# A change to a kernel

A Trainium2 kernel in raw Bass. Each change is traced through the code before it is run; then its result is given, and at the end why.

## The inputs

From the reference program:

~~~python
kernel_name = 'mk_adj_preln_d2_adj_r2_8e2663'
~~~

The reference program's inputs, by name, type and shape:

~~~text
x: float32 [128, 128, 128]
adj: float32 [128, 128]
L0_gnn_W1: float32 [128, 128]
L0_gnn_b1: float32 [128]
L0_gnn_W2: float32 [128, 128]
L0_gnn_b2: float32 [128]
L1_gnn_Wg0: float32 [128, 128]
L1_gnn_bg0: float32 [128]
L1_gnn_Wg1: float32 [128, 128]
L1_gnn_bg1: float32 [128]
L1_gnn_Wih: float32 [4, 512, 128]
L1_gnn_Whh: float32 [4, 512, 128]
L1_gnn_bih: float32 [4, 512]
L1_gnn_bhh: float32 [4, 512]
~~~

## The kernel

This version passes the check below. Parts that the changes do not touch are left out, as marked.

~~~python
from contextlib import ExitStack
import concourse.bass as bass
from concourse import mybir
F32 = mybir.dt.float32
F16 = mybir.dt.float16
I32 = mybir.dt.int32
ALU = mybir.AluOpType
ACT = mybir.ActivationFunctionType
AX_X = mybir.AxisListType.X
N = 128
NB = 128
CB = 4
CW = CB * N
GROUP = 4
GROUPS = NB // (CB * GROUP)
SKIPS = 4
GATES = 4
EPS = 1e-5
LOAD_PARTS = 8
STEPS = N - 2
LN_PER_STEP = 2
PLAIN_STEPS = STEPS - NB // LN_PER_STEP
SHIFTS = 16
LOCAL_PASSES = 2
PASSES = 1 + LOCAL_PASSES
HALF = N // 2
REFINEMENTS = 3
CLOSE = 2e-6
DEFLATED = 3.4e-7
BIG = 1e18
TINY = 1e-30
GATE_BLOCK = (0, 2, 1, 3)
GATE_FUNC = (ACT.Sigmoid, ACT.Tanh, ACT.Sigmoid, ACT.Sigmoid)
I_, G_, F_, O_ = range(4)
LSTM_BATCHES = {1: 4, 2: 8, 3: 8, 4: 16}
LO_SCALE = 2048.0
WEIGHT_TOP = 2.0 ** 14
EXPONENT_BITS = 0x7F800000
SPLIT_BLOCKS = 2 * (SKIPS - 1) * GATES
SPLIT = SPLIT_BLOCKS * N
def gates_of(step):
    return [I_, G_, F_, O_] if step > 0 else [I_, G_, O_]
def lstm_plan():
    plan, units, gates, prods = {}, 0, 0, 0
    for p in range(1, SKIPS + 1):
        iters = NB // LSTM_BATCHES[p] // 2
        per_gates = 2 * sum(len(gates_of(s)) for s in range(p))
        per_prods = 2 * (p - 1)
        plan[p] = dict(iters=iters, units0=units, gates0=gates, prods0=prods,
                       units=2 * p, gates=per_gates, prods=per_prods)
        units += iters * 2 * p
        gates += iters * per_gates
        prods += iters * per_prods
    return plan, units
PLAN, UNITS = lstm_plan()
def unit_offsets(stream, step):
    gates = sum(2 * len(gates_of(s)) for s in range(step)) + stream * len(gates_of(step))
    prods = 2 * (step - 1) + stream if step > 0 else 0
    return 2 * step + stream, gates, prods
def build_program(nc, x, adj, W1, b1, W2, b2, Wg0, bg0, Wg1, bg1, Wih, Whh, bih, bhh, out):
    with ExitStack() as ctx:
        def sb(name, shape):
            return ctx.enter_context(nc.sbuf_tensor(name, shape, F32))
        def sem(name):
            return ctx.enter_context(nc.semaphore(name))
        X = sb("X", [N, NB * N])
        H = sb("H", [N, NB * N])
        gate_weights = sb("gate_weights", [N, GATES * N])
        split_weights = ctx.enter_context(nc.sbuf_tensor("split_weights", [N, 3 * SPLIT], F16))
        w_hi, w_lo, w_hi_small = (split_weights[:, i * SPLIT:(i + 1) * SPLIT] for i in range(3))
        ident16 = ctx.enter_context(nc.sbuf_tensor("ident16", [N, 2 * N], F16))
# ... lines 72 to 76 left out
        U = sb("U", [N, N])
        U_T = sb("U_T", [N, N])
# ... lines 79 to 98 left out
        def tile(width=N):
            taken[0] += width
            assert taken[0] <= 12 * CW
            return work[:, taken[0] - width:taken[0]]
# ... lines 103 to 109 left out
        Y, Y_T, LU, E = tile(), tile(), tile(), tile()
        pivots_v = pivots.rearrange("p (k s) -> p k s", s=SHIFTS)
        def slot(i):
            return work[:, i * CW:(i + 1) * CW]
        ln_slot = [slot(j) for j in range(GROUP)]
        slot_a = [slot(GROUP + j) for j in range(GROUP)]
        slot_b = [slot(2 * GROUP + j) for j in range(GROUP)]
        gate_slot = [[slot(6 * a + g) for g in range(4)] for a in range(2)]
        c_slot = [slot(6 * a + 4) for a in range(2)]
        h_slot = [slot(6 * a + 5).bitcast(F16) for a in range(2)]
# ... lines 120 to 122 left out
        Hv = H16.rearrange("p (b k t) -> p b k t", k=2, t=N)
        staged_weights = H[:, 0:2 * SKIPS * GATES * N].rearrange("p (m c) -> p m c", c=N)
        used_blocks = [m for m in range(2 * SKIPS * GATES) if not SKIPS * GATES <= m < SKIPS * GATES + GATES]
        N_BLOCKS = len(used_blocks)
        scaled_weights = H[:, NB * N - SPLIT:]
        squares = H[:, 2 * SKIPS * GATES * N:2 * SKIPS * GATES * N + SPLIT]
        bank = [ctx.enter_context(nc.psum_tensor(f"bank{i}", [N, 512], F32)) for i in range(8)]
        p_x, p_row, p_prod, p_q = (bank[i][:, 0:N] for i in range(4))
# ... lines 131 to 159 left out
        g1_psum, g1_ready, mix_psum, state_ready = sem("g1_psum"), sem("g1_ready"), sem("mix_psum"), sem("state_ready")
        gate_psum, gate_ready, c_ready, tanh_ready = sem("gate_psum"), sem("gate_ready"), sem("c_ready"), sem("tanh_ready")
        h_ready, cell_prod, product_ready, hi_ready = sem("h_ready"), sem("cell_prod"), sem("product_ready"), sem("hi_ready")
        squares_ready, w_max_ready, w_max_row, w_max2_ready = sem("squares_ready"), sem("w_max_ready"), sem("w_max_row"), sem("w_max2_ready")
        w_root_ready, w_scale_ready, weights_scaled, weights_split = sem("w_root_ready"), sem("w_scale_ready"), sem("weights_scaled"), sem("weights_split")
        h_turned, result_ready = sem("h_turned"), sem("result_ready")
        GATES_AHEAD, H_AHEAD, STATES_AHEAD, X1_AHEAD = 8, 2, GROUP, GROUP
        def rows4(a):
            return a.rearrange("p (b d) -> p b d", d=N)
        def windows(p, b0, step, part):
            return Hv[:, bass.ds(b0, LSTM_BATCHES[p]), part, step:step + p * (N // p - 1) + 1:p]
        def unit(t, p):
            nb, nw = LSTM_BATCHES[p], N // p
            return t[:, 0:nb * nw].rearrange("p (b w) -> p b w", w=nw)
# ... lines 174 to 194 left out
        WEIGHT_LOADS = 16 * 12
        @block.gpsimd
        def _(gp):
# ... lines 198 to 215 left out
            pool.tensor_copy(ident16[:, 0:N], ident[:, 0:N]).then_inc(consts, 1)
            pool.tensor_scalar(ident16[:, N:2 * N], ident[:, 0:N], 1.0 / LO_SCALE, None, ALU.mult).then_inc(consts, 1)
            gp.wait_ge(weights_loaded, WEIGHT_LOADS)
            half, first, per = SPLIT // 2, GATES * N, SKIPS * GATES * N
            for i in range(2):
                w = H[:, i * per + first:(i + 1) * per]
# ... lines 222 to 225 left out
            pool.tensor_tensor(w_lo, scaled_weights, w_hi, ALU.subtract).then_inc(weights_split, 1)
            pool.tensor_scalar(w_hi_small, w_hi, 1.0 / LO_SCALE, None, ALU.mult).then_inc(weights_split, 1)
            gp.wait_ge(ln1_done, NB)
            gp.wait_ge(vectors_ready, 1)
# ... lines 230 to 236 left out
        def _(act):
            A_ = nc.scalar
            act.wait_ge(degree_ready, 1)
            A_.activation(small[:, 4:5], small[:, 3:4], ACT.Sqrt).then_inc(degree_root, 1)
            act.wait_ge(consts, 10)
            A_.copy(e_next, ident[:, 1:2]).then_inc(e_next_ready, 1)
            with act.Fori(0, STEPS) as k:
                act.wait_ge(x_col_ready, k + 1)
                A_.activation(x_diag, ident[:, 0:N], ACT.Copy, scale=x_col).then_inc(x_diag_ready, 1)
                A_.copy(e_now, ident[:, bass.ds(k + 1, 1)]).then_inc(columns_ready, 1)
                A_.copy(below_now, below[:, bass.ds(k + 1, 1)]).then_inc(columns_ready, 1)
                act.wait_ge(prod_ready, k + 1)
                A_.activation(small[:, 10:11], p_norm2, ACT.Sqrt, bias=tiny_col).then_inc(norm_ready, 1)
                act.wait_ge(next_row_psum, k + 1)
                A_.copy(next_row, p_row).then_inc(next_row_ready, 1)
                A_.copy(e_next, ident[:, bass.ds(k + 2, 1)]).then_inc(e_next_ready, 1)
            def ln_std():
                A_.activation(ln_var[:, :], ln_var[:, :], ACT.Sqrt, bias=eps_col, scale=1.0 / N).then_inc(ln_std_ready, 1)
            act.wait_ge(ln_var_ready, 1)
            ln_std()
            act.wait_ge(w_max2_ready, 1)
            A_.activation(w_root, w_max2, ACT.Sqrt).then_inc(w_root_ready, 1)
            act.wait_ge(w_scale_ready, 1)
            for m in range(N_BLOCKS // 4):
                act.wait_ge(blocks_turned, 4 * (m + 1))
                if m == 0:
                    A_.copy(gate_weights[:, :], bank[4][:, :]).then_inc(blocks_copied, 1)
                else:
                    A_.activation(scaled_weights[:, (m - 1) * 512:m * 512], bank[4 + m % 4][:, :], ACT.Copy,
                                  scale=w_scale).then_inc(blocks_copied, 1)
            act.wait_ge(blocks_copied, N_BLOCKS // 4)
            A_.copy(sign_tmp[:, 58:59], w_root).then_inc(weights_scaled, SPLIT_BLOCKS // 4)
            act.wait_ge(weights_split, 2)
            act.wait_ge(ln_scales, 2)
            with act.Fori(0, NB) as b:
                A_.activation(H[:, bass.ds(b * N, N)], X[:, bass.ds(b * N, N)], ACT.Relu,
                              bias=ln_shift[:, bass.ds(b, 1)], scale=ln_scale[:, bass.ds(b, 1)]).then_inc(ln1_done, 1)
            act.wait_ge(y_norm2, 1)
            A_.activation(small[:, 31:32], small[:, 30:31], ACT.Sqrt).then_inc(y_norm, 1)
            A_.copy(sign_tmp[:, 63:64], small[:, 30:31]).then_inc(gate_ready, GATES_AHEAD)
            A_.copy(sign_tmp[:, 62:63], small[:, 30:31]).then_inc(state_ready, STATES_AHEAD)
            A_.copy(sign_tmp[:, 61:62], small[:, 30:31]).then_inc(x1_ready, X1_AHEAD)
            act.wait_ge(vectors_ready, 1)
            with act.Fori(0, GROUPS) as g:
                for j in range(GROUP):
                    act.wait_ge(agg_psum, g * GROUP + (j + 1))
                    A_.copy(slot_a[j], bank[j][:, :]).then_inc(agg_ready, 1)
                for j in range(GROUP):
                    act.wait_ge(hidden_psum, g * GROUP + (j + 1))
                    A_.activation(slot_b[j], bank[4 + j][:, :], ACT.Relu, bias=b1_col).then_inc(hidden_ready, 1)
            act.wait_ge(ln_var_ready, 2)
            ln_std()
            act.wait_ge(ln_scales, 4)
            def normalise(g, j):
                for b in range(CB):
                    at = g * (GROUP * CB) + (j * CB + b)
                    last = A_.activation(ln_slot[j][:, b * N:(b + 1) * N], X[:, bass.ds(at * N, N)], ACT.Relu,
                                         bias=ln_shift[:, bass.ds(at, 1)], scale=ln_scale[:, bass.ds(at, 1)])
                last.then_inc(ln2_ready, 1)
            def second_layer(g, more):
                for j in range(GROUP):
                    act.wait_ge(g0_biased, g * GROUP + (j + 1))
                    A_.activation(slot_b[j], slot_b[j], ACT.Relu).then_inc(g0_ready, 1)
                if more:
                    for j in range(GROUP):
                        act.wait_ge(z_psum, g * GROUP + (j + 1))
                        normalise(g + 1, j)
                for j in range(GROUP):
                    act.wait_ge(mix_psum, g * GROUP + (j + 1))
                    A_.activation(H[:, bass.ds(g * (GROUP * CW) + j * CW, CW)], bank[4 + j][:, :], ACT.Relu).then_inc(state_ready, 1)
            for j in range(GROUP):
                normalise(0, j)
            with act.Fori(0, GROUPS - 1) as g:
                second_layer(g, True)
            second_layer(GROUPS - 1, False)
            A_.activation(sign_tmp[:, 51:52], small[:, 30:31], ACT.Sigmoid)
            for p in range(1, SKIPS + 1):
                L = PLAN[p]
                with act.Fori(0, L['iters']) as it:
                    def gates(a, s):
                        u, g, _ = unit_offsets(a, s)
                        act.wait_ge(h_ready, it * L['units'] + (L['units0'] + u - 1 + H_AHEAD))
                        for n, gi in enumerate(gates_of(s)):
                            act.wait_ge(gate_psum, it * L['gates'] + (L['gates0'] + g + n + 1))
                            c = (p - 1) * GATES + GATE_BLOCK[gi]
                            A_.activation(unit(gate_slot[a][gi], p), unit(bank[4 * a + gi], p), GATE_FUNC[gi],
                                          bias=bias_cols[:, c:c + 1],
                                          scale=1.0 if p == 1 else w_descale).then_inc(gate_ready, 1)
                    def tanh_c(a, s):
                        u, _, _ = unit_offsets(a, s)
                        act.wait_ge(c_ready, it * L['units'] + (L['units0'] + u + 1))
                        A_.activation(unit(gate_slot[a][G_], p), unit(c_slot[a], p), ACT.Tanh).then_inc(tanh_ready, 1)
                    for s in range(p):
                        for a in range(2):
                            gates(a, s)
                            tanh_c(a, s)
        @block.tensor
        def _(pe):
            T = nc.tensor
            def mm(dst, lhsT, rhs, **kw):
                return T.matmul(dst, lhsT, rhs, start=kw.get("start", True), stop=kw.get("stop", True))
            pe.wait_ge(small_loaded, 16)
            pe.wait_ge(consts, 10)
            mm(bank[0][:, 0:1], adj_s[:, :], ones[:, 0:1]).then_inc(degree_psum, 1)
            pe.wait_ge(inv_root_ready, 1)
            mm(p_row, small[:, 6:7].to_broadcast([N, N]), ident[:, 0:N]).then_inc(inv_root_row, 1)
            pe.wait_ge(half_lap_ready, 1)
            T.transpose(p_x, B, ident[:, 0:N]).then_inc(half_lap_T, 1)
            with pe.Fori(0, STEPS) as k:
                pe.wait_ge(e_next_ready, k + 1)
                pe.wait_ge(x_col_ready, k + 1)
                mm(p_alpha, x_col.to_broadcast([N, N]), e_next).then_inc(alpha_psum, 1)
                pe.wait_ge(a_ready, k + 1)
                mm(bank[2][:, 0:N + 1], x_col.to_broadcast([N, N]), AX).then_inc(prod_ready, 1)
                mm(p_row, e_next.to_broadcast([N, N]), A).then_inc(next_row_psum, 1)
                pe.wait_ge(x_diag_ready, k + 1)
                mm(p_x, ones[:, :], x_diag).then_inc(x_row_ready, 1)
                pe.wait_ge(v_ready, k + 1)
                pe.wait_ge(q_ready, k + 1)
                mm(p_q, small[:, 14:15].to_broadcast([N, N]), Q_T).then_inc(vq_ready, 1)
            pe.wait_ge(tri_ready, 2)
            mm(p_x, ones[:, :], x_diag).then_inc(tri_rows, 1)
            mm(p_row, ones[:, :], Z).then_inc(tri_rows, 1)
            pe.wait_ge(w_max_ready, 1)
            mm(p_q, w_max.to_broadcast([N, N]), ident[:, 0:N]).then_inc(w_max_row, 1)
            pe.wait_ge(setup_dve, 1)
            T.transpose(bank[4][:, 0:20], bias_rows[:, :], ident[0:20, 0:20]).then_inc(setup_pe, 1)
            T.transpose(bank[5][:, 0:N], adj_s[:, :], ident[:, 0:N]).then_inc(setup_pe, 1)
            pe.wait_ge(setup_dve, 2)
            mm(bank[6][:, 0:N], b2_col.to_broadcast([N, N]), ident[:, 0:N]).then_inc(setup_pe, 1)
            mm(bank[7][:, 0:N], bg1_col.to_broadcast([N, N]), ident[:, 0:N]).then_inc(setup_pe, 1)
            pe.wait_ge(setup_dve, 3)
            mm(bank[4][:, 0:N], ones[:, :], adj_T[:, :]).then_inc(setup_pe, 1)
            pe.wait_ge(setup_dve, 6)
            for m in range(N_BLOCKS):
                if m >= 16:
                    pe.wait_ge(blocks_copied, m // 4 - 3)
# ... lines 374 to 390 left out
                mm(p_q, small[:, 3:4].to_broadcast([N, N]), ident[:, 0:N]).then_inc(lam_row, 1)
                pe.wait_ge(e_ready, r + 1)
                mm(p_x, U_T[:, :], E).then_inc(correction_psum, 1)
                mm(p_row, E, U_T[:, :]).then_inc(correction_psum, 1)
            pe.wait_ge(signed_ready, 1)
            T.transpose(p_x, U_T[:, :], ident[:, 0:N]).then_inc(signed_turned, 1)
            def per_batch(dst, src, rhs):
                for b in range(CB):
                    last = mm(dst[:, b * N:(b + 1) * N], src[:, b * N:(b + 1) * N], rhs)
                return last
            pe.wait_ge(vectors_ready, 1)
            with pe.Fori(0, GROUPS) as g:
                def nth(j):
                    return g * GROUP + (j + 1)
                for j in range(GROUP):
                    pe.wait_ge(ln_slot_ready, nth(j))
                    per_batch(bank[j], ln_slot[j], U[:, :]).then_inc(agg_psum, 1)
                for j in range(GROUP):
                    pe.wait_ge(agg_ready, nth(j))
                    pe.wait_ge(x1_ready, g * GROUP + (j + 1 - GROUP + X1_AHEAD))
                    mm(bank[4 + j][:, :], w1[:, :], slot_a[j]).then_inc(hidden_psum, 1)
                for j in range(GROUP):
                    pe.wait_ge(hidden_ready, nth(j))
                    per_batch(bank[j], slot_b[j], w2[:, :]).then_inc(mlp_psum, 1)
                for j in range(GROUP):
                    pe.wait_ge(mlp_ready, nth(j))
                    mm(bank[4 + j][:, :], U_T[:, :], slot_a[j]).then_inc(back_psum, 1)
            with pe.Fori(0, GROUPS) as g:
                def nth(j):
                    return g * GROUP + (j + 1)
                for j in range(GROUP):
                    pe.wait_ge(ln2_ready, nth(j))
                    per_batch(bank[j], ln_slot[j], adj_T[:, :]).then_inc(z_psum, 1)
                for j in range(GROUP):
                    pe.wait_ge(z_ready, nth(j))
                    pe.wait_ge(state_ready, g * GROUP + (j + 1 - GROUP + STATES_AHEAD))
                    mm(bank[4 + j][:, :], wg0[:, :], slot_a[j]).then_inc(g0_psum, 1)
                for j in range(GROUP):
                    pe.wait_ge(g0_ready, nth(j))
                    per_batch(bank[j], slot_b[j], wg1[:, :]).then_inc(g1_psum, 1)
                for j in range(GROUP):
                    pe.wait_ge(g1_ready, nth(j))
                    per_batch(bank[4 + j], slot_a[j], adj_T[:, :]).then_inc(mix_psum, 1)
            def high_passes(dst, m, hi, first):
                mm(dst, w_lo[:, m * N:(m + 1) * N], hi, start=first, stop=False)
                return mm(dst, w_hi[:, m * N:(m + 1) * N], hi, start=False, stop=False)
            def low_pass(dst, m, lo, last):
                return mm(dst, w_hi_small[:, m * N:(m + 1) * N], lo, start=False, stop=last)
            pe.wait_ge(weights_split, 3)
            pe.wait_ge(consts, 12)
            pe.wait_ge(state_ready, GROUPS * GROUP + STATES_AHEAD)
            for p in range(1, SKIPS + 1):
                L, nb = PLAN[p], LSTM_BATCHES[p]
                pe.wait_ge(h_ready, L['units0'] + H_AHEAD)
                with pe.Fori(0, L['iters']) as it:
                    for s in range(p):
                        for a in range(2):
                            u, g, _ = unit_offsets(a, s)
                            if s > 0:
                                read = unit_offsets(a, s - 1)[1] + len(gates_of(s - 1))
                            else:
                                read = -len(gates_of(p - 1)) if a == 0 else 0
                            pe.wait_ge(gate_ready, it * L['gates'] + (L['gates0'] + GATES_AHEAD + read))
                            for gi in gates_of(s):
                                dst = unit(bank[4 * a + gi], p)
                                if p == 1:
                                    w_in = gate_weights[:, GATE_BLOCK[gi] * N:(GATE_BLOCK[gi] + 1) * N]
                                    mm(dst, w_in, rows4(H[:, bass.ds(it * (2 * CW) + a * CW, CW)])).then_inc(gate_psum, 1)
                                else:
                                    m = (p - 2) * GATES + GATE_BLOCK[gi]
                                    x_hi, x_lo = (windows(p, it * (2 * nb) + a * nb, s, k) for k in range(2))
                                    high_passes(dst, m, x_hi, True)
                                    ins = low_pass(dst, m, x_lo, s == 0)
                                    if s == 0:
                                        ins.then_inc(gate_psum, 1)
                            if s == 0:
                                continue
                            h_hi, h_lo = (unit(h_slot[a][:, k * CW:(k + 1) * CW], p) for k in range(2))
                            pe.wait_ge(hi_ready, it * L['units'] + (L['units0'] + u - 1))
                            for n, gi in enumerate(gates_of(s)):
                                dst = unit(bank[4 * a + gi], p)
                                m = (p - 2) * GATES + GATE_BLOCK[gi] + SPLIT_BLOCKS // 2
                                high_passes(dst, m, h_hi, False)
                                if n == 0:
                                    pe.wait_ge(h_ready, it * L['units'] + (L['units0'] + u - 1 + H_AHEAD))
                                low_pass(dst, m, h_lo, True).then_inc(gate_psum, 1)
            def turn_back(c, j, read):
                if read is not None:
                    pe.wait_ge(result_ready, read)
                for b in range(CB):
                    at = c * (2 * CB) + (j * CB + b)
                    dst = bank[j][:, b * N:(b + 1) * N]
                    mm(dst, H16[:, bass.ds(at * (2 * N), N)], ident16[:, 0:N], stop=False)
                    last = mm(dst, H16[:, bass.ds(at * (2 * N) + N, N)], ident16[:, N:2 * N], start=False)
                last.then_inc(h_turned, 1)
            pe.wait_ge(h_ready, UNITS + H_AHEAD)
            for j in range(2):
                turn_back(0, j, None)
            with pe.Fori(1, NB // CB // 2) as c:
                for j in range(2):
                    turn_back(c, j, c * 2 + (j - 1))
        @block.vector
        def _(dve):
            V = nc.vector
            done = [0]
            def then(ins):
                done[0] += 1
                ins.then_inc(dve_step, 1)
                dve.wait_ge(dve_step, done[0])
            def c(i):
                return small[:, i:i + 1]
            def stt(dst, in0, scalar, in1, op0, op1):
                return V.scalar_tensor_tensor(dst, in0, scalar, in1, op0, op1)
            def diagonal(dst, src):
                return V.tensor_tensor_reduce(scratch, src, ident[:, 0:N], 1.0, 0.0, ALU.mult, ALU.add, dst)
            dve.wait_ge(small_loaded, 16)
            dve.wait_ge(consts, 10)
            dve.wait_ge(degree_psum, 1)
            then(V.tensor_reduce(c(0), adj_s[:, :], AX_X, ALU.add))
            then(diagonal(c(1), adj_s[:, :]))
            then(V.tensor_tensor(c(2), c(0), c(1), ALU.subtract))
            then(V.tensor_tensor(c(0), c(2), bank[0][:, 0:1], ALU.add))
            then(V.tensor_scalar(c(1), c(0), 0.0, None, ALU.is_gt))
            then(stt(c(2), c(1), -1.0, c(0), ALU.mult, ALU.add))
            V.tensor_scalar(c(3), c(2), 1.0, None, ALU.add).then_inc(degree_ready, 1)
            dve.wait_ge(degree_root, 1)
            then(V.reciprocal(c(5), c(4)))
            then(V.tensor_tensor(c(7), c(5), c(5), ALU.mult))
            then(stt(c(8), c(7), -0.5, c(3), ALU.mult, ALU.mult))
            then(stt(c(9), c(8), 1.5, c(5), ALU.add, ALU.mult))
            V.tensor_tensor(c(6), c(9), c(1), ALU.mult).then_inc(inv_root_ready, 1)
            then(stt(scratch, ident[:, 0:N], c(0), adj_s[:, :], ALU.mult, ALU.subtract))
            dve.wait_ge(inv_root_row, 1)
            then(V.tensor_tensor(Z, scratch, p_row, ALU.mult))
            dve.wait_ge(inv_root_ready, 1)
            V.tensor_scalar(B, Z, c(6), 0.5, ALU.mult, ALU.mult).then_inc(half_lap_ready, 1)
            dve.wait_ge(half_lap_T, 1)
            dve.wait_ge(half_lap_ready, 1)
            then(V.tensor_tensor(lap, B, p_x, ALU.add))
            V.memset(c(31), 0.0).then_inc(h_ready, H_AHEAD)
            V.tensor_copy(A, lap).then_inc(a_ready, 1)
            V.tensor_tensor(x_col, lap[:, 0:1], below[:, 0:1], ALU.mult).then_inc(x_col_ready, 1)
            V.tensor_copy(Q_T, ident[:, 0:N]).then_inc(q_ready, 1)
            before, OPS = done[0], 12
            sgn, neg_abs, sigma, nonzero, v_col = c(11), c(12), c(10), c(13), c(14)
            alpha, beta, nden, rden, ntau, tv_col, bv = c(15), c(16), c(17), c(18), c(19), c(20), c(21)
            next_v, next_b = c(8), c(9)
            def reflect(k, with_stats):
                step = [0]
                def ops(ins):
                    step[0] += 1
                    ins.then_inc(dve_step, 1)
                def after(n):
                    dve.wait_ge(dve_step, k * OPS + (before + n))
                if with_stats:
                    for i in range(LN_PER_STEP):
                        b = k * LN_PER_STEP + (i - PLAIN_STEPS * LN_PER_STEP)
                        V.bn_stats(ln_stats[:, bass.ds(b * 6, 6)], X[:, bass.ds(b * N, N)])
                dve.wait_ge(alpha_psum, k + 1)
                V.tensor_copy(alpha, p_alpha).then_inc(alpha_ready, 1)
                dve.wait_ge(alpha_ready, k + 1)
                ops(stt(neg_abs, alpha, -1.0, alpha, ALU.mult, ALU.min))
                ops(V.tensor_scalar(sgn, alpha, 0.0, 2.0, ALU.is_ge, ALU.mult))
                dve.wait_ge(columns_ready, k * 2 + 2)
                after(2)
                dve.wait_ge(norm_ready, k + 1)
                ops(stt(nden, neg_abs, sigma, sigma, ALU.subtract, ALU.mult))
                ops(stt(beta, sgn, -1.0, sigma, ALU.add, ALU.mult))
                ops(stt(nonzero, neg_abs, neg_abs, p_norm2, ALU.mult, ALU.is_lt))
                after(3)
                ops(V.reciprocal(rden, nden))
                after(4)
                stt(v_col, e_now, beta, x_col, ALU.mult, ALU.add).then_inc(v_ready, 1)
                dve.wait_ge(next_row_ready, k + 1)
                ops(stt(Z, next_row, beta, p_prod, ALU.mult, ALU.add))
                dve.wait_ge(v_ready, k + 1)
                stt(tv_col, v_col, rden, nonzero, ALU.mult, ALU.mult).then_inc(tv_ready, 1)
                ops(V.tensor_tensor(ntau, rden, nonzero, ALU.mult))
                dve.wait_ge(x_row_ready, k + 1)
                ops(V.tensor_tensor(p_x[:, bass.ds(k + 1, 1)], alpha, beta, ALU.add))
                dve.wait_ge(tv_ready, k + 1)
                ops(stt(B, Z, tv_col, A, ALU.mult, ALU.add))
                ops(stt(next_v, alpha, beta, below_now, ALU.add, ALU.mult))
                after(10)
                V.tensor_tensor_reduce(scratch, B, p_x, ntau, 0.0, ALU.mult, ALU.add, bv).then_inc(bv_ready, 1)
                ops(V.tensor_tensor(next_b, B[:, bass.ds(k + 1, 1)], below_now, ALU.mult))
                after(12)
                stt(x_col, next_v, bv, next_b, ALU.mult, ALU.add).then_inc(x_col_ready, 1)
                stt(A, p_x, bv, B, ALU.mult, ALU.add).then_inc(a_ready, 1)
                dve.wait_ge(vq_ready, k + 1)
                stt(Q_T, p_q, tv_col, Q_T, ALU.mult, ALU.add).then_inc(q_ready, 1)
                assert step[0] == OPS
            with dve.Fori(0, PLAIN_STEPS) as k:
                reflect(k, False)
# ... lines 585 to 591 left out
            def ln_variance():
                def half(i):
                    return ln_stats[:, i:6 * (NB - 1) + i + 1:6]
                then(V.tensor_tensor(ln_var[:, :], half(1), half(4), ALU.subtract))
                then(stt(ln_var[:, :], ln_var[:, :], N / 4.0, ln_var[:, :], ALU.mult, ALU.mult))
                then(V.tensor_tensor(ln_var[:, :], ln_var[:, :], half(2), ALU.add))
                then(V.tensor_tensor(ln_mean2[:, :], half(1), half(4), ALU.add))
                V.tensor_tensor(ln_var[:, :], ln_var[:, :], half(5), ALU.add).then_inc(ln_var_ready, 1)
            def ln_factors(n):
                dve.wait_ge(ln_std_ready, n)
                V.reciprocal(ln_scale[:, :], ln_var[:, :]).then_inc(ln_scales, 1)
                dve.wait_ge(ln_scales, 2 * n - 1)
                stt(ln_shift[:, :], ln_mean2[:, :], -0.5, ln_scale[:, :], ALU.mult, ALU.mult).then_inc(ln_scales, 1)
# ... lines 605 to 612 left out
            then(V.tensor_reduce(w_max2, p_q, AX_X, ALU.max))
            V.tensor_scalar(w_max2, w_max2, TINY, None, ALU.max).then_inc(w_max2_ready, 1)
            dve.wait_ge(w_root_ready, 1)
            then(V.tensor_scalar(w_power.bitcast(I32), w_root.bitcast(I32), EXPONENT_BITS, None, ALU.bitwise_and))
            then(V.tensor_scalar(w_descale, w_power, 1.0 / WEIGHT_TOP, None, ALU.mult))
            V.reciprocal(w_scale, w_descale).then_inc(w_scale_ready, 1)
            dve.wait_ge(weights_loaded, WEIGHT_LOADS)
# ... lines 620 to 628 left out
            dve.wait_ge(setup_dve, 2)
            V.tensor_scalar(bg0_term[:, :], bank[4][:, 0:N], bg0_col, None, ALU.mult).then_inc(setup_dve, 1)
            then(stt(scratch, e_row, -1.0, e_row, ALU.mult, ALU.mult))
            then(V.tensor_scalar(neg_e2, scratch, 1e-30, None, ALU.subtract))
            then(stt(scratch, e_row, -1.0, e_row, ALU.mult, ALU.max))
            then(V.tensor_reduce(c(22), scratch, AX_X, ALU.max))
# ... lines 635 to 640 left out
            def nonzero_pivot(pivot):
                return V.tensor_scalar(pivot, pivot, TINY, None, ALU.add)
            def count_negative(ps, go):
                all_shifts = shifts.unsqueeze(1).to_broadcast([N, HALF, SHIFTS])
# ... lines 645 to 668 left out
                go(stt(pivots_v[:, HALF, :], recips[:, 0:SHIFTS], neg_e2[:, HALF - 1:HALF], pivots_v[:, HALF, :],
                       ALU.mult, ALU.add))
                go(V.tensor_scalar(pivots, pivots, 0.0, None, ALU.is_lt))
                go(V.tensor_reduce(counts, pivots.rearrange("p (k s) -> p s k", s=SHIFTS), AX_X, ALU.add))
            then(V.tensor_scalar(cell, width, 1.0 / (N * SHIFTS), None, ALU.mult))
            then(V.tensor_scalar(width, cell, float(SHIFTS), None, ALU.mult))
            then(V.tensor_scalar(tmp, row_index, width, low, ALU.mult, ALU.add))
            then(V.tensor_scalar(shifts, shift_index[:, :], cell, tmp, ALU.mult, ALU.add))
# ... lines 677 to 686 left out
            with dve.Fori(1, PASSES) as ps:
                step = [0]
                def then_pass(ins):
                    step[0] += 1
                    ins.then_inc(dve_step, 1)
                    dve.wait_ge(dve_step, ps * PASS_OPS + (pass0 - PASS_OPS + step[0]))
                then_pass(V.tensor_scalar(cell, width, 1.0 / (SHIFTS + 1), None, ALU.mult))
                then_pass(V.tensor_scalar(shifts, shift_index[:, :], cell, low, ALU.mult, ALU.add))
                count_negative(ps, then_pass)
                then_pass(V.tensor_scalar(shifts, counts, row_index, None, ALU.is_le))
                then_pass(V.tensor_reduce(below_count, shifts, AX_X, ALU.add))
                then_pass(stt(tmp, below_count, cell, low, ALU.mult, ALU.add))
# ... lines 699 to 703 left out
            then(stt(lam, width, 0.5, low, ALU.mult, ALU.add))
            then(V.tensor_scalar(d_less_lam, d_row, lam, None, ALU.subtract))
            V.tensor_copy(q_fwd[:, 0:1], d_less_lam[:, 0:1]).then_inc(fwd_pivot, 1)
            V.tensor_copy(q_bwd[:, N - 1:N], d_less_lam[:, N - 1:N]).then_inc(bwd_pivot, 1)
# ... lines 708 to 730 left out
            then(V.tensor_reduce(tmp, scratch, AX_X, ALU.min))
            then(V.tensor_scalar(twist, scratch, tmp, None, ALU.is_le))
            ratio_up, ratio_down = Z, B
            then(V.memset(ratio_up[:, 0:1], 0.0))
# ... lines 735 to 745 left out
            then(V.reciprocal(tmp, c(31)))
            V.tensor_scalar(Y_T, Z, tmp, None, ALU.mult).then_inc(y_ready, 1)
            dve.wait_ge(y_turned, 1)
            V.tensor_copy(Y, p_x).then_inc(y_copied, 1)
            def s(a, b):
                return sign_tmp[:, a:b]
# ... lines 752 to 755 left out
            then(V.tensor_scalar(tmp7, e_row[:, 15:N - 1:16], 0.0, 2.0, ALU.is_ge, ALU.mult))
            then(V.tensor_scalar(deflated, tmp7, -1.0, None, ALU.add))
            then(V.tensor_tensor(tmp7, deflated, Y_T[:, 16:N:16], ALU.mult))
            then(V.tensor_tensor(ends, tmp7, Y_T[:, 15:N - 1:16], ALU.add))
            then(V.tensor_tensor(tmp7, ends, e_row[:, 15:N - 1:16], ALU.mult))
            then(stt(deflated, tmp7, -1.0, tmp7, ALU.mult, ALU.max))
            then(V.tensor_scalar(deflated, deflated, DEFLATED, None, ALU.is_le))
            then(V.tensor_tensor(scratch, Y_T, Y_T, ALU.mult))
            then(V.tensor_reduce(e8, scratch.rearrange("p (b c) -> p b c", b=8), AX_X, ALU.add))
# ... lines 765 to 768 left out
            def choose(dst, tmp_, flag, yes, no):
                then(V.tensor_tensor(tmp_, yes, no, ALU.subtract))
                then(V.tensor_tensor(dst, tmp_, flag, ALU.mult))
                then(V.tensor_tensor(dst, dst, no, ALU.add))
# ... lines 773 to 776 left out
            then(V.tensor_scalar(t1, final, 0.0, -2.0, ALU.is_ge, ALU.mult))
            then(V.tensor_scalar(sign, t1, 1.0, None, ALU.add))
            dve.wait_ge(qy_psum, 2)
            V.tensor_copy(U[:, :], p_row).then_inc(u_ready, 1)
            V.tensor_copy(U_T[:, :], p_prod).then_inc(ut_ready, 1)
            refine0, REFINE_OPS = done[0], 14
            with dve.Fori(0, REFINEMENTS) as r:
                step = [0]
                def then_refine(ins):
                    step[0] += 1
                    ins.then_inc(dve_step, 1)
                    dve.wait_ge(dve_step, r * REFINE_OPS + (refine0 + step[0]))
# ... lines 789 to 801 left out
                dve.wait_ge(lam_ready, r + 1)
                then_refine(V.tensor_scalar(gap, p_q, lam_col, None, ALU.subtract))
                then_refine(stt(scratch, gap, -1.0, gap, ALU.mult, ALU.max))
                then_refine(V.tensor_scalar(scratch, scratch, CLOSE, None, ALU.is_le))
                then_refine(V.tensor_tensor(gap, gap, scratch, ALU.add))
                then_refine(V.reciprocal(d_less_lam, gap))
# ... lines 808 to 817 left out
            dve.wait_ge(ut_ready, REFINEMENTS + 1)
            V.tensor_scalar(U_T[:, :], U_T[:, :], sign, None, ALU.mult).then_inc(signed_ready, 1)
            dve.wait_ge(signed_turned, 1)
            V.tensor_copy(U[:, :], p_x).then_inc(vectors_ready, 1)
            def per_row(t):
                return t[:, :].unsqueeze(1).to_broadcast([N, CB, N])
            with dve.Fori(0, GROUPS) as g:
                for j in range(GROUP):
                    dve.wait_ge(mlp_psum, g * GROUP + (j + 1))
                    V.tensor_tensor(rows4(slot_a[j]), rows4(bank[j][:, :]), per_row(b2_row), ALU.add).then_inc(mlp_ready, 1)
                for j in range(GROUP):
                    chunk = X[:, bass.ds(g * (GROUP * CW) + j * CW, CW)]
                    dve.wait_ge(back_psum, g * GROUP + (j + 1))
                    V.tensor_tensor(chunk, chunk, bank[4 + j][:, :], ALU.add).then_inc(x1_ready, 1)
                    dve.wait_ge(x1_ready, g * GROUP + (j + 1 + X1_AHEAD))
                    dve.wait_ge(x_loaded, 16 * LOAD_PARTS)
                    for b in range(CB):
                        at = g * (GROUP * CB) + (j * CB + b)
                        last = V.bn_stats(ln_stats[:, bass.ds(at * 6, 6)], X[:, bass.ds(at * N, N)])
                last.then_inc(stats_ready, 1)
            dve.wait_ge(stats_ready, GROUPS)
            ln_variance()
            ln_factors(2)
            with dve.Fori(0, GROUPS) as g:
                for j in range(GROUP):
                    dve.wait_ge(z_psum, g * GROUP + (j + 1))
                    V.tensor_copy(slot_a[j], bank[j][:, :]).then_inc(z_ready, 1)
                for j in range(GROUP):
                    dve.wait_ge(g0_psum, g * GROUP + (j + 1))
                    V.tensor_tensor(rows4(slot_b[j]), rows4(bank[4 + j][:, :]), per_row(bg0_term), ALU.add).then_inc(g0_biased, 1)
                for j in range(GROUP):
                    dve.wait_ge(g1_psum, g * GROUP + (j + 1))
                    V.tensor_tensor(rows4(slot_a[j]), rows4(bank[j][:, :]), per_row(bg1_row), ALU.add).then_inc(g1_ready, 1)
            for p in range(1, SKIPS + 1):
                L, nb = PLAN[p], LSTM_BATCHES[p]
                with dve.Fori(0, L['iters']) as it:
                    def cell_state(a, s_):
                        u, g, pr = unit_offsets(a, s_)
                        gates0 = L['gates0'] + GATES_AHEAD + g
                        i_, g_, f_, o_ = (unit(t, p) for t in gate_slot[a])
                        c_ = unit(c_slot[a], p)
                        dve.wait_ge(gate_ready, it * L['gates'] + (gates0 + 2))
                        if s_ == 0:
                            V.tensor_tensor(c_, i_, g_, ALU.mult).then_inc(c_ready, 1)
                            return
                        V.tensor_tensor(i_, i_, g_, ALU.mult).then_inc(cell_prod, 1)
                        dve.wait_ge(gate_ready, it * L['gates'] + (gates0 + 3))
                        V.tensor_tensor(f_, f_, c_, ALU.mult).then_inc(cell_prod, 1)
                        dve.wait_ge(cell_prod, it * (2 * L['prods']) + 2 * (L['prods0'] + pr + 1))
                        V.tensor_tensor(c_, i_, f_, ALU.add).then_inc(c_ready, 1)
                    def hidden_state(a, s_):
                        u, _, _ = unit_offsets(a, s_)
                        dve.wait_ge(tanh_ready, it * L['units'] + (L['units0'] + u + 1))
                        o_, tanh_ = unit(gate_slot[a][O_], p), unit(gate_slot[a][G_], p)
                        if s_ < p - 1:
                            hi, lo = (unit(h_slot[a][:, k * CW:(k + 1) * CW], p) for k in range(2))
                        else:
                            hi, lo = (windows(p, it * (2 * nb) + a * nb, p - 1, k) for k in range(2))
                        stt(o_, o_, LO_SCALE, tanh_, ALU.mult, ALU.mult).then_inc(product_ready, 1)
                        dve.wait_ge(product_ready, it * L['units'] + (L['units0'] + u + 1))
                        V.tensor_scalar(hi, o_, 1.0 / LO_SCALE, None, ALU.mult).then_inc(hi_ready, 1)
                        dve.wait_ge(hi_ready, it * L['units'] + (L['units0'] + u + 1))
                        stt(lo, hi, -LO_SCALE, o_, ALU.mult, ALU.add).then_inc(h_ready, 1)
                    for s_ in range(p):
                        for a in range(2):
                            cell_state(a, s_)
                            hidden_state(a, s_)
            with dve.Fori(0, NB // CB // 2) as it:
                for j in range(2):
                    chunk_ = X[:, bass.ds(it * (2 * CW) + j * CW, CW)]
                    dve.wait_ge(h_turned, it * 2 + (j + 1))
                    V.tensor_tensor(chunk_, chunk_, bank[j][:, :], ALU.add).then_inc(result_ready, 1)
_INS = ['x', 'adj', 'L0_gnn_W1', 'L0_gnn_b1', 'L0_gnn_W2', 'L0_gnn_b2', 'L1_gnn_Wg0', 'L1_gnn_bg0', 'L1_gnn_Wg1',
        'L1_gnn_bg1', 'L1_gnn_Wih', 'L1_gnn_Whh', 'L1_gnn_bih', 'L1_gnn_bhh']
_OUTS = [((NB, N, N), 'float32')]
def kernel(**inputs):
    import numpy as _np
    import concourse.bacc as _bacc
    from concourse import mybir as _mybir
    from concourse.bass_utils import run_bass_kernel_spmd as _run
    nc = _bacc.Bacc("TRN2", target_bir_lowering=False, num_devices=1)
    arrays, args = {}, []
    for name in _INS:
        a = _np.ascontiguousarray(inputs[name])
        arrays[f"in_{name}_dram"] = a
        args.append(nc.dram_tensor(f"in_{name}_dram", a.shape, _mybir.dt.from_np(a.dtype), kind="ExternalInput").ap())
    for i, (shape, dtype) in enumerate(_OUTS):
        dt = _mybir.dt.from_np(_np.dtype(dtype))
        args.append(nc.dram_tensor(f"out_{i}_dram", shape, dt, kind="ExternalOutput").ap())
    build_program(nc, *args)
    r = _run(nc, [arrays], core_ids=[0])
    return r.results[0]["out_0_dram"]
~~~

## The check

Each version is built for the chip and then run in the instruction-level simulator with its race detector on. The run must end, and the outputs must be finite and agree with the reference within bounds. A version can fail by a data race, a semaphore race, a deadlock, NaN or inf, wrong values, a read of memory that it has not written, or a refusal by the build. The simulator fills memory that was never written with NaN and refuses most reads of bytes that still belong to an earlier tile.

## Change 1, to the kernel above

~~~diff
--- before.py
+++ after.py
@@ -315,8 +315,12 @@
                 with act.Fori(0, L['iters']) as it:
                     def gates(a, s):
                         u, g, _ = unit_offsets(a, s)
-                        act.wait_ge(h_ready, it * L['units'] + (L['units0'] + u - 1 + H_AHEAD))
+                        last_unit = it * L['units'] + (L['units0'] + u - 1 + H_AHEAD)
                         for n, gi in enumerate(gates_of(s)):
+                            if gi == G_:
+                                act.wait_ge(product_ready, last_unit)
+                            if gi == F_:
+                                act.wait_ge(h_ready, last_unit)
                             act.wait_ge(gate_psum, it * L['gates'] + (L['gates0'] + g + n + 1))
                             c = (p - 1) * GATES + GATE_BLOCK[gi]
                             A_.activation(unit(gate_slot[a][gi], p), unit(bank[4 * a + gi], p), GATE_FUNC[gi],
@@ -441,7 +445,8 @@
             pe.wait_ge(state_ready, GROUPS * GROUP + STATES_AHEAD)
             for p in range(1, SKIPS + 1):
                 L, nb = PLAN[p], LSTM_BATCHES[p]
-                pe.wait_ge(h_ready, L['units0'] + H_AHEAD)
+                if p > 1:
+                    pe.wait_ge(h_ready, L['units0'] - PLAN[p - 1]['units'] + H_AHEAD)
                 with pe.Fori(0, L['iters']) as it:
                     for s in range(p):
                         for a in range(2):
@@ -483,7 +488,8 @@
                     mm(dst, H16[:, bass.ds(at * (2 * N), N)], ident16[:, 0:N], stop=False)
                     last = mm(dst, H16[:, bass.ds(at * (2 * N) + N, N)], ident16[:, N:2 * N], start=False)
                 last.then_inc(h_turned, 1)
-            pe.wait_ge(h_ready, UNITS + H_AHEAD)
+            pe.wait_ge(h_ready, UNITS - PLAN[SKIPS]['units'] + H_AHEAD)
+            pe.wait_ge(gate_ready, PLAN[SKIPS]['gates0'] + PLAN[SKIPS]['iters'] * PLAN[SKIPS]['gates'] + GATES_AHEAD)
             for j in range(2):
                 turn_back(0, j, None)
             with pe.Fori(1, NB // CB // 2) as c:
@@ -528,6 +534,7 @@
             dve.wait_ge(half_lap_ready, 1)
             then(V.tensor_tensor(lap, B, p_x, ALU.add))
             V.memset(c(31), 0.0).then_inc(h_ready, H_AHEAD)
+            V.memset(c(30), 0.0).then_inc(product_ready, H_AHEAD)
             V.tensor_copy(A, lap).then_inc(a_ready, 1)
             V.tensor_tensor(x_col, lap[:, 0:1], below[:, 0:1], ALU.mult).then_inc(x_col_ready, 1)
             V.tensor_copy(Q_T, ident[:, 0:N]).then_inc(q_ready, 1)
@@ -873,11 +880,12 @@
                             hi, lo = (unit(h_slot[a][:, k * CW:(k + 1) * CW], p) for k in range(2))
                         else:
                             hi, lo = (windows(p, it * (2 * nb) + a * nb, p - 1, k) for k in range(2))
-                        stt(o_, o_, LO_SCALE, tanh_, ALU.mult, ALU.mult).then_inc(product_ready, 1)
-                        dve.wait_ge(product_ready, it * L['units'] + (L['units0'] + u + 1))
-                        V.tensor_scalar(hi, o_, 1.0 / LO_SCALE, None, ALU.mult).then_inc(hi_ready, 1)
+                        product = unit(gate_slot[a][F_], p)
+                        stt(product, o_, LO_SCALE, tanh_, ALU.mult, ALU.mult).then_inc(product_ready, 1)
+                        dve.wait_ge(product_ready, it * L['units'] + (L['units0'] + u + 1 + H_AHEAD))
+                        V.tensor_scalar(hi, product, 1.0 / LO_SCALE, None, ALU.mult).then_inc(hi_ready, 1)
                         dve.wait_ge(hi_ready, it * L['units'] + (L['units0'] + u + 1))
-                        stt(lo, hi, -LO_SCALE, o_, ALU.mult, ALU.add).then_inc(h_ready, 1)
+                        stt(lo, hi, -LO_SCALE, product, ALU.mult, ALU.add).then_inc(h_ready, 1)
                     for s_ in range(p):
                         for a in range(2):
                             cell_state(a, s_)
~~~

### Trace

Step 1. The diff in order.
- ACT `gates`: the single wait on `h_ready` before all gates becomes a wait on `product_ready` before G_ and on `h_ready` before F_. I_ and O_ have none of their own. This touches `gate_slot` and banks 0-7.
- PE phase start: `h_ready >= units0 + H_AHEAD` becomes, for p > 1, a value lower by `PLAN[p - 1]['units']`. This touches H16 windows and gate banks.
- PE before `turn_back`: the `h_ready` value drops by one p = 4 iteration, and a wait on the full `gate_ready` count is added.
- DVE: `V.memset(c(30), 0.0)` adds 2 to `product_ready`.
- DVE `hidden_state`: the product goes to the F_ slot instead of over `o_`, and its wait gains H_AHEAD.

Step 2. Constants. Units per iteration are 2, 4, 6, 8. Iterations are 16, 8, 8, 4. So `units0` is 0, 32, 64, 112 and UNITS is 144. Gates per iteration for p = 1 are 2 * 3 = 6, so p = 2 has `gates0` = 96. For p = 2 they are 2 * (3 + 4) = 14, so p = 3 has 208.

Step 3. Does the I_ write now overtake a reader? The previous unit of the same stream is u-2. Its I_ slot is read up to the instruction that increments `c_ready`. ACT passes `act.wait_ge(c_ready, ...)` in `tanh_c` for u-2 before reaching gates of u. Closed by that line.

Step 4. G_ and O_. Unit u-2 reads both last in `stt(product, o_, LO_SCALE, tanh_, ...)`. ACT waits `product_ready >= units0 + u - 1 + 2` (plus the iteration term), which with 2 preset means products through u-2 are complete. O_ follows G_ in both lists from `gates_of`. For the first unit the value is 1, met by the memset. The slots' GNN readers are behind ACT's `mix_psum` and `gate_psum` waits. This closes.

Step 5. F_ slot. For s > 0, ACT writes F_ after `h_ready` covers the `lo` of u-2, which read the product there. DVE then reads F_ for `f_ * c_` and `i_ + f_`, and the latter raises `c_ready`. ACT's tanh follows, and DVE waits `tanh_ready` before writing the product, so the slot is free.

At s = 0 ACT does not write F_. The DVE product of u could meet the `lo` read of u-2. Between them stand DVE's own `c_` instruction of u, ACT's tanh and the `tanh_ready` wait. The Trainium skill gives the Vector queue as strict FIFO, and the `c_` instruction is issued after that `lo`; its completion reaches DVE through ACT. The order holds.

Step 6. New first reads. `hi` and `lo` read `product` after `product_ready >= ... + u + 1 + 2`, which includes this unit's own increment. The bytes are written first, in fp32, in SBUF, with the same shapes as `o_`.

Step 7. `c(30)`: column 30 is used by ACT after `y_norm2`. The memset is early on DVE, and the printed lines show no earlier value there that is still needed. The writer of column 30 is in left-out lines, so nothing beyond that is claimed. All `product_ready` increments come from DVE in order, so no wait can be met by a foreign increment.

Step 8. PE data at the phase start. p = 2 waits 32 - 2 + 2 = 32, so 30 units, batches 0..119, are done. Its first iteration reads batches 0..15. p = 3 waits 64 - 4 + 2 = 62; the last p = 2 iteration holds batches 112..127, and the first p = 3 iteration reads 0..15. p = 4 waits 112 - 6 + 2 = 108 and reads 0..31. In iteration 0 at s = 1, the `h_ready` wait of `units0 + u - 1 + H_AHEAD` covers a unit of the new phase, hence every unit of the old one. The H16 reads are ordered.

Step 9. The removed wait also guarded PSUM. Does the remaining wait free the banks? For s = 0, a = 0 the code has `read = -len(gates_of(p - 1)) if a == 0 else 0`, then waits `gate_ready >= gates0 + GATES_AHEAD + read`. The subtraction stands for the gates of the last stream-1 unit before. Inside phase p that unit is step p - 1, so the length is right. At iteration 0 the preceding unit belongs to phase p - 1, whose last step is p - 2.

For p = 3 and p = 4, `gates_of(2)` and `gates_of(1)`, then `gates_of(3)` and `gates_of(2)`, all have length 4, so the count fits.

For p = 2, `gates_of(1)` has 4 but phase 1's last unit used `gates_of(0)`, with 3. PE waits for 96 + 8 - 4 = 100, that is 92 real gate activations.

Step 10. Which activation is left out? In phase 1, iteration 15, ACT's stream-0 gates are I_ = 91st, G_ = 92nd, O_ = 93rd. Stream 1 has 94th to 96th. So PE may begin phase 2 while the 93rd, the O_ Sigmoid reading `bank[3]`, is unfinished. Unit 0 of phase 2 writes `bank[4 * a + gi]` for gi = I_, G_, O_, that is banks 0, 1 and 3. The third group is `high_passes` into bank 3 with `start=True`.

Step 11. Does anything else order the two? The new `h_ready >= 32` covers units 0..29 only; the O_ read in question belongs to unit 30. PE's earlier wait for unit 31 is `gate_ready >= 90 + 8`, which is weaker. No wait stands between the I_, G_ and O_ groups at s = 0, since `hi_ready` is reached only for s > 0. The former `h_ready >= 32 + 2` covered unit 31, and through it O_ of unit 30; that was the line making the miscount harmless. The six matmuls into banks 0 and 1 only give ACT time and are not an order.

The Trainium skill's PSUM page states that a TensorE write and a ScalarE read on one bank and quadrant must be kept apart by software, because the hardware does not arbitrate.

Step 12. The remaining place, `turn_back`: the full `gate_ready` count frees banks 0 and 1. Chunk 0 reads batches 0..7, while the last p = 4 iteration writes 96..127. For c >= 1 the `result_ready` waits follow DVE work issued after the whole LSTM. This closes.

Step 13. Weighing. The slot changes and data windows hold. The one fault is the phase 1 to phase 2 boundary: PE's write of bank 3 is unordered with ACT's 93rd gate read. It lacks a happens-before edge on every schedule, whatever values result. The forecast is a data race on PSUM bank 3, reported by the race detector.

Verdict before the run: it fails with a data race (chance of passing: 7 in 100).

### Result

The version failed with a data race.

~~~text
PsumBankConflict: PSUM bank conflict (core 0): PE WRITE(bank3) and the earlier Activation READ(bank3) both use PSUM bank 3, partitions 0-31, and nothing orders them: the earlier instruction is Activation instruction #1281 and engine PE is only synchronized with Activation instructions through #1280.
Prior Instruction I-658 : ACT Activation wait:S[gate_psum]>=R[Activation_tmp_655] out=[dt.float32@work_set+1536:[[6144, 128], [1, 512]]] in=[dt.float32@bank3_set:[[512, 128], [1, 512]], dt.float32@bias_cols_set+3:[[20, 128], [1, 1]], 1, 0] func=ActivationFunctionType.Sigmoid  update:S[gate_ready]++1
Current Instruction I-1425 :  PE Matmult out=[dt.float32@bank3_set:[[512, 128], [1, 512]]] in=[dt.float16@H_set:R[PE_tmp_1411][[32768, 128], [256, 8], [2, 64]], dt.float16@split_weights_set+3456:[[9216, 128], [1, 128]]] start_tensor_calc=True stop_tensor_calc=False tile_size=(128, 128) tile_position=(0, 0) 
~~~

## Trying a fix

Steps 9 to 11 found it: Activation I-658, the Sigmoid for O_ reading `bank3_set`, is instruction #1281, the 93rd gate. PE's I-1425 is the phase 2 matmul, ordered only through #1280, because `gates_of(p - 1)` subtracts 4 where phase 1's last unit has 3.

~~~diff
--- before.py
+++ after.py
@@ -448,4 +448,5 @@
                 if p > 1:
                     pe.wait_ge(h_ready, L['units0'] - PLAN[p - 1]['units'] + H_AHEAD)
+                    pe.wait_ge(gate_ready, L['gates0'] + GATES_AHEAD - len(gates_of(p - 2)))
                 with pe.Fori(0, L['iters']) as it:
                     for s in range(p):
~~~

At the start of phase 2 PE now waits for 96 + 8 - 3 = 101, which covers the 93rd gate activation. Phases 3 and 4 subtract 4, as their loops already do. The matmuls counted are all issued before the wait, so no deadlock can come of it. Inside a phase the loop's own count is right. The remaining risk is a second fault hidden behind this one, in the slot reuse or the early reads of H16; a recount found none. Chance of passing: 90 in 100.

The patched version passed the check.

The run confirms that the added wait orders the bank 3 read before phase 2's matmuls and that nothing hidden stops the check; the patched version was not run on a chip. It cures the fault, giving up a little overlap: the groups into banks 0 and 1 now also wait for the 93rd activation. For phases 3 and 4 the line repeats the loop's own count. The expression `read` itself is another place to mend.

## Why change 1 failed

The rule, from the PSUM page of the Trainium skill: a TensorE write and a ScalarE access to one bank and quadrant must be ordered by software, since the hardware does not arbitrate.

The miscount also stands in the original kernel. There `pe.wait_ge(h_ready, L['units0'] + H_AHEAD)` demanded 34, so all 32 units of phase 1, and their gate reads, were finished. With change 1, a chip could report `PSUM_COLLISION` or read wrong data; how often the six earlier matmuls would hide it was not measured.

The trace in hindsight. The forecast was right, and steps 9 to 11 decided it. Step 7 leans on left-out lines for column 30's writer; the patched version keeps that memset, so the simulator raised no objection to it. The slot moves of steps 3 to 6, the data windows of step 8 and `turn_back` in step 12 also passed unchanged in the simulator, which settles nothing about the chip. The trace named no second fault, and the run showed none.

To carry over. When a broad wait at a phase boundary is weakened, recompute each remaining count that looks back into the previous phase with that phase's own lengths, and check that every PSUM bank's last reader is still covered.
